# V projection evacuated by the scalar engine with the bias added on GpSimd, router top-2 weighting shifted one step on the vector queue, and the first batch's loads reordered

A Trainium2 kernel in raw Bass, reviewed for correctness before it was run.

## The reference

~~~python
import numpy as np
import jax
import jax.numpy as jnp
def _softmax(x, axis=-1):
    return jax.nn.softmax(x, axis=axis)
def _gelu(x):
    return jax.nn.gelu(x, approximate=True)
def _silu(x):
    return jax.nn.silu(x)
def _sigmoid(x):
    return jax.nn.sigmoid(x)
def _layernorm(x, axis=-1, eps=1e-05):
    m = jnp.mean(x, axis=axis, keepdims=True)
    v = jnp.var(x, axis=axis, keepdims=True)
    return (x - m) / jnp.sqrt(v + eps)
def _scatter_add(tgt, idx, src, axis=0):
    return tgt.at[idx].add(src)
def _segment_sum(src, seg, n):
    return jax.ops.segment_sum(src, seg, n)
kernel_name = 'mk_sandwich_d1_jaxref_r4_c14b80'
def setup_inputs(seed: int=0):
    np.random.seed(seed)
    _w = jnp.asarray
    def _L0_attn_setup():
        import jax, jax.numpy as jnp
        import numpy as np
        D_MODEL = 256
        N_HEADS = 16
        HEAD_DIM = D_MODEL // N_HEADS
        MAX_LEN = 512
        BATCH = 2
        SEQ = 512
        key = jax.random.key(seed)
        ks = jax.random.split(key, 10)
        s = 1.0 / np.sqrt(D_MODEL)
        inp = {'x': jax.random.normal(ks[0], (BATCH, SEQ, D_MODEL), dtype=jnp.float32), 'Wq': jax.random.uniform(ks[1], (D_MODEL, D_MODEL), jnp.float32, -s, s), 'bq': jax.random.uniform(ks[2], (D_MODEL,), jnp.float32, -s, s), 'Wk': jax.random.uniform(ks[3], (D_MODEL, D_MODEL), jnp.float32, -s, s), 'bk': jax.random.uniform(ks[4], (D_MODEL,), jnp.float32, -s, s), 'Wv': jax.random.uniform(ks[5], (D_MODEL, D_MODEL), jnp.float32, -s, s), 'bv': jax.random.uniform(ks[6], (D_MODEL,), jnp.float32, -s, s), 'Wo': jax.random.uniform(ks[7], (D_MODEL, D_MODEL), jnp.float32, -s, s), 'bo': jax.random.uniform(ks[8], (D_MODEL,), jnp.float32, -s, s), 'rel_emb': jax.random.normal(ks[9], (MAX_LEN * 2 - 1, HEAD_DIM), dtype=jnp.float32)}
        return inp
    _L0_attn_in = _L0_attn_setup()
    def _L0_ffn_setup():
        import jax, jax.numpy as jnp
        import numpy as np
        B, S, D = (8, 1024, 256)
        E, R, K = (6, 16, 2)
        key = jax.random.key(seed)
        ks = jax.random.split(key, 9)
        sc = 0.02
        return {'x': jax.random.normal(ks[0], (B, S, D), jnp.float32), 'base_W': jax.random.normal(ks[1], (D, D), jnp.float32) * sc, 'base_b': jax.random.normal(ks[2], (D,), jnp.float32) * sc, 'shared_A': jax.random.normal(ks[3], (R, D), jnp.float32) * sc, 'shared_B': jax.random.normal(ks[4], (D, R), jnp.float32) * sc, 'routed_A': jax.random.normal(ks[5], (E, R, D), jnp.float32) * sc, 'routed_B': jax.random.normal(ks[6], (E, D, R), jnp.float32) * sc, 'router_W': jax.random.normal(ks[7], (E, D), jnp.float32) * sc, 'router_b': jax.random.normal(ks[8], (E,), jnp.float32) * sc}
    _L0_ffn_in = _L0_ffn_setup()
    _d = {'L0_attn_x': _L0_attn_in['x'], 'L0_attn_Wq': _L0_attn_in['Wq'], 'L0_attn_bq': _L0_attn_in['bq'], 'L0_attn_Wk': _L0_attn_in['Wk'], 'L0_attn_bk': _L0_attn_in['bk'], 'L0_attn_Wv': _L0_attn_in['Wv'], 'L0_attn_bv': _L0_attn_in['bv'], 'L0_attn_Wo': _L0_attn_in['Wo'], 'L0_attn_bo': _L0_attn_in['bo'], 'L0_attn_rel_emb': _L0_attn_in['rel_emb'], 'L0_ffn_base_W': _L0_ffn_in['base_W'], 'L0_ffn_base_b': _L0_ffn_in['base_b'], 'L0_ffn_shared_A': _L0_ffn_in['shared_A'], 'L0_ffn_shared_B': _L0_ffn_in['shared_B'], 'L0_ffn_routed_A': _L0_ffn_in['routed_A'], 'L0_ffn_routed_B': _L0_ffn_in['routed_B'], 'L0_ffn_router_W': _L0_ffn_in['router_W'], 'L0_ffn_router_b': _L0_ffn_in['router_b']}
    _x0 = _d['L0_attn_x']
    _d['L0_attn_x'] = jax.random.normal(jax.random.fold_in(jax.random.key(seed), 1), (16, 1024, 256), dtype=_x0.dtype)
    del _x0
    return _d
def reference(L0_attn_x, L0_attn_Wq, L0_attn_bq, L0_attn_Wk, L0_attn_bk, L0_attn_Wv, L0_attn_bv, L0_attn_Wo, L0_attn_bo, L0_attn_rel_emb, L0_ffn_base_W, L0_ffn_base_b, L0_ffn_shared_A, L0_ffn_shared_B, L0_ffn_routed_A, L0_ffn_routed_B, L0_ffn_router_W, L0_ffn_router_b):
    def _L0_attn_ref(x, Wq, bq, Wk, bk, Wv, bv, Wo, bo, rel_emb):
        import jax, jax.numpy as jnp
        import numpy as np
        D_MODEL = 256
        N_HEADS = 16
        HEAD_DIM = D_MODEL // N_HEADS
        MAX_LEN = 512
        BATCH = 2
        SEQ = 512
        B, L, _ = x.shape
        def lin(x, W, b):
            return jnp.einsum('bld,ed->ble', x, W) + b
        def split_heads(t):
            return t.reshape(B, L, N_HEADS, HEAD_DIM).transpose(0, 2, 1, 3)
        q = split_heads(lin(x, Wq, bq))
        k = split_heads(lin(x, Wk, bk))
        v = split_heads(lin(x, Wv, bv))
        r = jnp.arange(L)
        idx = r[None, :] - r[:, None] + (MAX_LEN - 1)
        rel = rel_emb[idx]
        qk = jnp.einsum('bhld,bhrd->bhlr', q, k) / np.sqrt(HEAD_DIM)
        qk = qk + jnp.einsum('bhld,lrd->bhlr', q, rel)
        att = jax.nn.softmax(qk, axis=-1)
        out = jnp.einsum('bhlr,bhrd->bhld', att, v)
        out = out.transpose(0, 2, 1, 3).reshape(B, L, D_MODEL)
        return lin(out, Wo, bo)
    def _L0_ffn_ref(x, base_W, base_b, shared_A, shared_B, routed_A, routed_B, router_W, router_b):
        import jax, jax.numpy as jnp
        import numpy as np
        B, S, D = (8, 1024, 256)
        E, R, K = (6, 16, 2)
        base_out = jax.lax.stop_gradient(jnp.einsum('bsi,oi->bso', x, base_W) + base_b)
        shared_out = jnp.einsum('bsr,or->bso', jnp.einsum('bsi,ri->bsr', x, shared_A), shared_B)
        logits = jnp.einsum('bsi,ei->bse', x, router_W) + router_b
        gate = jax.nn.softmax(logits, axis=-1)
        topk_w, topk_i = jax.lax.top_k(gate, K)
        sparse_w = jnp.sum(jax.nn.one_hot(topk_i, E, dtype=gate.dtype) * topk_w[..., None], axis=-2)
        sparse_w = sparse_w / (jnp.sum(sparse_w, axis=-1, keepdims=True) + 1e-06)
        h = jnp.einsum('bsi,eri->bser', x, routed_A)
        routed_outs = jnp.einsum('bser,eor->bseo', h, routed_B)
        routed_out = jnp.einsum('bseo,bse->bso', routed_outs, sparse_w)
        return base_out + shared_out + routed_out
    x = L0_attn_x
    x = x + _layernorm(_L0_attn_ref(_layernorm(x, axis=-1), L0_attn_Wq, L0_attn_bq, L0_attn_Wk, L0_attn_bk, L0_attn_Wv, L0_attn_bv, L0_attn_Wo, L0_attn_bo, L0_attn_rel_emb), axis=-1)
    x = x + _layernorm(_L0_ffn_ref(_layernorm(x, axis=-1), L0_ffn_base_W, L0_ffn_base_b, L0_ffn_shared_A, L0_ffn_shared_B, L0_ffn_routed_A, L0_ffn_routed_B, L0_ffn_router_W, L0_ffn_router_b), axis=-1)
    return x
_drawn_inputs = setup_inputs
def setup_inputs(seed=0):
    import zlib
    import numpy as np
    out = dict(_drawn_inputs(seed))
    spreads = {}
    factors = {}
    for name, (base, spread) in spreads.items():
        noise = np.random.default_rng([zlib.crc32(name.encode()), seed]).standard_normal(out[name].shape)
        drawn = base * np.exp(spread * noise) if base else spread * noise
        out[name] = jnp.asarray(drawn.astype(out[name].dtype))
    for name, factor in factors.items():
        out[name] = (out[name] * factor).astype(out[name].dtype)
    return out
~~~

## The kernel before

This version passed the check below.

Parts that the change does not touch are left out, as marked.

~~~python
from contextlib import ExitStack
import numpy as np
import concourse.bass as bass
from concourse import mybir
B, L, D = 16, 1024, 256
H, HD = 16, 16
MAX_LEN = 512
NREL = 2 * MAX_LEN - 1
E, R = 6, 16
P = 128
NT = B * L // P
TPB = L // P
JC = L // P
NJP = JC // 2
IW = 32
NI = P // IW
NG = NJP * NI
ROWS = 96
SPLIT = (0, 0, 1)
SPLIT_ST = (0, 1, 0)
TWC = 3 * P
NU = 2 * L
NA = R + E * R
NH = NA + E
EPS = 1e-5
NBUF = 3
def buffer(t, g):
    return (t * NG + g) % NBUF
def sandwich_kernel(nc, x, wqT, bq, wkT, bk, wvT, bv, woT, bo, relT, baseT, base_b,
                    shAT, shBT, roAT, roBT, rtT, rtb, out):
    f32, f16 = mybir.dt.float32, mybir.dt.float16
    ALU = mybir.AluOpType
    ACT = mybir.ActivationFunctionType
    AX = mybir.AxisListType
    qk_s = nc.dram_tensor("qk_s", (2, 2, B + 1, D, L), f16, kind="Internal").ap()
    v_s = nc.dram_tensor("v_s", ((B + 1) * TPB, P, H * 32), f32, kind="Internal").ap()
    t_s = nc.dram_tensor("t_s", (2, HD, NU + 1), f16, kind="Internal").ap()
    tw_s = nc.dram_tensor("tw_s", (ROWS, NU), f16, kind="Internal").ap()
    ctx = ExitStack()
    with ctx:
        def sb(name, shape, dt=f32):
            return ctx.enter_context(nc.sbuf_tensor(name, shape, dt))
        def sem(name):
            return ctx.enter_context(nc.semaphore(name))
# ... lines 45 to 68 left out
        b_qk = sb("b_qk", [P, 4])
        b_v = sb("b_v", [P, D])
        b_o = sb("b_o", [P, D])
        b_base = sb("b_base", [P, D])
        b_rt = sb("b_rt", [P, E])
        relf = sb("relf", [HD, NREL])
        tf = sb("tf", [HD, NU + 1])
        th = sb("th", [HD, NU + 1], f16)
        tl = sb("tl", [HD, NU + 1], f16)
        tw = sb("tw", [ROWS, NJP, TWC], f16)
        ks = sb("ks", [ROWS, H // 2, L], f16)
# ... lines 80 to 91 left out
        nmin = sb("nmin", [P, H])
        dm = sb("dm", [P, NJP, H])
        wst = sb("wst", [P, NJP, H])
        wp = sb("wp", [P, NJP, H, 17])
        osum = sb("osum", [P, H, 17])
        rden = sb("rden", [P, H])
        o = sb("o", [P, H, HD])
        oT = sb("oT", [P, 2, P])
        oT2 = sb("oT2", [P, 2, 2, P], f16)
        xin = sb("xin", [P, D])
        xn = sb("xn", [P, D])
        xT = sb("xT", [P, 2, P])
        xT2 = sb("xT2", [P, 2, 2, P], f16)
        st0 = sb("st0", [P, 6])
        mv0 = sb("mv0", [P, 2])
        ve0 = sb("ve0", [P, 1])
        rs0 = sb("rs0", [P, 1])
        qkf = sb("qkf", [P, 4, P])
        qkb = sb("qkb", [P, 4, P])
        qkh = sb("qkh", [P, 4, P], f16)
        qkl = sb("qkl", [P, 4, P], f16)
        vpad = sb("vpad", [P, H, 32])
        xr = sb("xr", [P, D])
        y0 = sb("y0", [P, D])
        y = sb("y", [P, D])
        yn = sb("yn", [P, D])
        x1 = sb("x1", [P, D])
        x1b = sb("x1b", [P, D])
        xn1 = sb("xn1", [P, D])
        x1T = sb("x1T", [P, 2, P])
        x1T2 = sb("x1T2", [P, 2, 2, P], f16)
        st1 = sb("st1", [P, 6])
        mv1 = sb("mv1", [P, 2])
        ve1 = sb("ve1", [P, 1])
        rs1 = sb("rs1", [P, 1])
        st2 = sb("st2", [P, 6])
        mv2 = sb("mv2", [P, 2])
        ve2 = sb("ve2", [P, 1])
        rs2 = sb("rs2", [P, 1])
        st3 = sb("st3", [P, 6])
        mv3 = sb("mv3", [P, 2])
        ve3 = sb("ve3", [P, 1])
        rs3 = sb("rs3", [P, 1])
# ... lines 135 to 159 left out
        sc = ctx.enter_context(nc.psum_tensor("sc", [P, 6, 512], f32))
        pw = ctx.enter_context(nc.psum_tensor("pw", [P, 512], f32))
        pm = ctx.enter_context(nc.psum_tensor("pm", [P, 512], f32))
# ... lines 163 to 210 left out
        s_eg = sem("s_eg")
        s_hw = sem("s_hw")
        s_hTp = sem("s_hTp")
        s_hT = sem("s_hT")
        s_y2p = sem("s_y2p")
        s_y20 = sem("s_y20")
        s_mv3 = sem("s_mv3")
        s_rs3 = sem("s_rs3")
        s_res = sem("s_res")
        s_out = sem("s_out")
        s_x = sem("s_x")
        s_mv0 = sem("s_mv0")
        s_rs0 = sem("s_rs0")
        s_xn = sem("s_xn")
        s_xTp = sem("s_xTp")
        s_xT = sem("s_xT")
        s_qkp = sem("s_qkp")
        s_qkf = sem("s_qkf")
        s_qks = sem("s_qks")
        s_qkst = sem("s_qkst")
        s_vp = sem("s_vp")
        s_v = sem("s_v")
        s_vst = sem("s_vst")
        s_nmr = sem("s_nmr")
        s_oT2 = sem("s_oT2")
        s_xT2 = sem("s_xT2")
        s_x1T2 = sem("s_x1T2")
        s_hT2 = sem("s_hT2")
        s_y = sem("s_y")
        s_yn = sem("s_yn")
        s_y2 = sem("s_y2")
        s_y2n = sem("s_y2n")
        s_step = sem("s_step")
        N_CONST = 20 * 16
        block = ctx.enter_context(nc.Block())
        def batch_of(t):
            return t // TPB
        assert (NT - 2) % NBUF == 0
        def passes(eng, tile):
            tile(-TPB, 0, att=False, proj=True, a=False, b=False)
            with eng.Fori(1, TPB) as n:
                tile(n - TPB, n, att=False, proj=True, a=False, b=False)
            tile(0, TPB, att=True, proj=True, a=False, b=False, ph=0)
            tile(1, TPB + 1, att=True, proj=True, a=True, b=False, ph=1)
            with nc.Fori(2, NT, NBUF, engines=(eng.engine,), hint_back_edge=True) as t:
                for k in range(NBUF):
                    tile(t + k, t + (k + TPB), att=True, proj=True, a=True, b=True, ph=(2 + k) % NBUF)
            tile(NT, None, att=False, proj=False, a=True, b=True, ph=NT % NBUF)
            tile(NT + 1, None, att=False, proj=False, a=False, b=True)
        @block.sync
        def _(sp):
# ... lines 262 to 274 left out
            for c in range(2):
                const(b_qk[:, c:c + 1], bq[c * P:(c + 1) * P].rearrange("(p a) -> p a", a=1))
                const(b_qk[:, 2 + c:3 + c], bk[c * P:(c + 1) * P].rearrange("(p a) -> p a", a=1))
            for dst, src in ((b_v, bv), (b_o, bo), (b_base, base_b), (b_rt, rtb)):
                const(dst[:, :], src.rearrange("(a n) -> a n", a=1).to_broadcast((P, src.shape[0])))
            const(xin[:, :], x[0:P, :])
# ... lines 281 to 287 left out
            for s in range(2):
                for k, part in enumerate(SPLIT_ST):
                    r = (3 * s + k) * HD
                    sp.dma_start(tw_s[r:r + HD, :], t_s[part, :, 1 - s:1 - s + NU]).then_inc(s_tws, 16)
            sp.wait_ge(s_tws, 6 * 16)
            def load_window(it, jp):
                u = (TPB - 1) * P - it * P + 2 * P * jp
                sp.dma_start(tw[:, jp, :], tw_s[:, bass.ds(u, TWC)] if not isinstance(u, int)
                             else tw_s[:, u:u + TWC]).then_inc(s_tw[jp], 16)
            def load_raw(b, it):
                for s in range(2):
                    for k, part in enumerate(SPLIT):
                        r = (3 * s + k) * HD
                        src = qk_s[part, 0, b].rearrange("(h d) t -> d h t", d=HD)
                        sp.dma_start(raw[r:r + HD, :, :], src[:, :, it * P:it * P + P] if isinstance(it, int)
                                     else src[:, :, bass.ds(it * P, P)]).then_inc(s_raw, 16)
            def load_keys(b, jp):
                for s in range(2):
                    for k, part in enumerate(SPLIT_ST):
# ... lines 307 to 309 left out
                        sp.dma_start(ks[r:r + HD, :, j:j + 2 * P], src[s, :, :, j:j + 2 * P])\
                          .then_inc(s_ks[jp], 16)
            def load_values(b, jp):
                n = b * TPB + 2 * jp
                src = v_s[n:n + 2] if isinstance(n, int) else v_s[bass.ds(n, 2)]
                sp.dma_start(vs[:, 2 * jp:2 * jp + 2, :, :].rearrange("p c h d -> p c (h d)"),
                             src.rearrange("c p f -> p c f")).then_inc(s_vs[jp], 16)
            def after(sem, value):
                sp.wait_ge(sem, value)
                sp.sem_inc(s_step, 1)
            def tile(b, it, att, proj, a, bb, new=False, last=False, end=False, wrap=False, first=False):
                t = b * TPB + it
                n = t + TPB
# ... lines 323 to 343 left out
                if att and not end:
# ... lines 345 to 347 left out
                    if last:
                        load_keys(b + 1, 0)
                if proj:
                    after(s_xn, n + 2)
                    row = it * P if wrap else (n + 2) * P
                    sp.dma_start(xin[:, :], x[row:row + P, :] if isinstance(row, int)
                                 else x[bass.ds(row, P), :]).then_inc(s_x, 16)
                if last and not end:
                    after(s_pv, t * NJP + 1)
                    load_values(b + 1, 0)
                if att and not end:
                    after(s_scores, t * NG + 2 * NI)
                    load_window(nit, 1)
                    if last:
                        load_keys(b + 1, 1)
                if proj:
                    after(s_qks, n + 1)
                    for part, src in ((0, qkh), (1, qkl)):
                        for sel in range(2):
                            dst = qk_s[part, sel, b + 1].rearrange("(c p) t -> p c t", p=P)
                            sp.dma_start(dst[:, :, it * P:it * P + P] if isinstance(it, int)
                                         else dst[:, :, bass.ds(it * P, P)],
                                         src[:, 2 * sel:2 * sel + 2, :]).then_inc(s_qkst, 16)
                if last and not end:
                    after(s_pv, t * NJP + 2)
                    load_values(b + 1, 1)
                if att and not end:
                    after(s_scores, t * NG + 3 * NI)
                    load_window(nit, 2)
                    if last:
                        load_keys(b + 1, 2)
                if proj:
                    after(s_v, n + 1)
                    dst = v_s[n] if isinstance(n, int) else v_s[bass.ds(n, 1)].rearrange("a p f -> (a p) f")
                    sp.dma_start(dst, vpad[:, :, :].rearrange("p h d -> p (h d)")).then_inc(s_vst, 16)
                if last and not end:
                    after(s_pv, t * NJP + 3)
                    load_values(b + 1, 2)
                if bb:
                    after(s_res, t - 1)
                    row = (t - 2) * P
                    sp.dma_start(out[row:row + P, :] if isinstance(row, int)
                                 else out[bass.ds(row, P), :], res[:, :]).then_inc(s_out, 16)
            tile(-1, 0, False, True, False, False)
            with sp.Fori(1, TPB) as it:
                tile(-1, it, False, True, False, False)
            sp.wait_ge(s_qkst, TPB * 64)
            sp.wait_ge(s_vst, TPB * 16)
            load_raw(0, 0)
            for jp in range(NJP):
                load_window(0, jp)
                load_keys(0, jp)
                load_values(0, jp)
            tile(0, 0, True, True, False, False, first=True)
            tile(0, 1, True, True, True, False)
            with sp.Fori(2, TPB - 1) as it:
                tile(0, it, True, True, True, True)
            tile(0, TPB - 1, True, True, True, True, last=True)
            def batch(b, wrap=False, turn=False, end=False):
                tile(b, 0, True, True, True, True, new=True, wrap=wrap)
                with sp.Fori(1, TPB - 1 - turn) as it:
                    tile(b, it, True, True, True, True, wrap=wrap)
                if turn:
                    tile(b, TPB - 2, True, True, True, True, wrap=True)
                tile(b, TPB - 1, True, True, True, True, last=True, end=end, wrap=wrap or turn)
            with sp.Fori(1, B - 2) as b:
                batch(b)
            batch(B - 2, turn=True)
            batch(B - 1, wrap=True, end=True)
            tile(B, 0, False, False, True, True)
            tile(B, 1, False, False, False, True)
            sp.wait_ge(s_out, NT * 16 + 16)
            sp.wait_ge(s_x, (NT + TPB + 1) * 16)
            sp.wait_ge(s_qkst, (NT + TPB) * 64)
            sp.wait_ge(s_vst, (NT + TPB) * 16)
        @block.gpsimd
        def _(pool):
# ... lines 425 to 434 left out
            g.memset(one[:, :], 1.0)
            g.memset(vpad[:, :, :], 1.0)
            g.memset(nmm[:, :, :], 0.0)
            pool.drain()
            def keep(v, op, base, pattern, mult):
                g.affine_select(out=v, in_=v, compare_op=op, fill=0.0, base=base, pattern=pattern,
# ... lines 441 to 452 left out
            keep(tri[:, :, :], ALU.is_gt, 0, [[1, E], [-1, E]], 0)
            pool.drain().then_inc(s_cpool, 1)
            def mask(i):
                src = raw[:, :, i * IW:(i + 1) * IW]
# ... lines 457 to 473 left out
            def tile(t, n, att, proj, a, b, ph=None):
# ... lines 475 to 481 left out
                if b:
                    pool.wait_ge(s_x1T, t - 1)
                    split([flat(x1T2[:, k, :, :]) for k in range(2)], flat(x1T[:, :, :]), s_x1T2)
                    g.tensor_copy(x1b[:, :], x1[:, :])
                if proj:
                    pool.wait_ge(s_xT, n + 1)
                    split([flat(xT2[:, k, :, :]) for k in range(2)], flat(xT[:, :, :]), s_xT2)
                    pool.wait_ge(s_mv0, n + 2)
                    rstd(rs0, mv0, ve0).then_inc(s_rs0, 1)
                if a:
                    pool.wait_ge(s_wst, t)
                    pool.wait_ge(s_part, t * NJP)
                    g.tensor_tensor(wp[:, :, :, :].rearrange("p j h d -> p (j h) d"),
                                    parts[:, :, :, :].rearrange("p j h d -> p (j h) d"),
                                    wst[:, :, :].rearrange("p j (h a) -> p (j h) a", a=1)
                                    .to_broadcast((P, NJP * H, 17)), ALU.mult).then_inc(s_wp, 1)
                    pool.drain()
                    wf = wp[:, :, :, :].rearrange("p j h d -> p (j h d)")
                    o2 = osum2[:, :, :, :].rearrange("p j h d -> p (j h d)")
                    n2 = 2 * H * 17
                    g.tensor_tensor(o2, wf[:, 0:n2], wf[:, n2:2 * n2], ALU.add)
                    pool.drain()
                    g.tensor_tensor(osum[:, :, :].rearrange("p h d -> p (h d)"), o2[:, 0:n2 // 2],
                                    o2[:, n2 // 2:n2], ALU.add).then_inc(s_osum, 1)
                if proj:
                    pool.wait_ge(s_qkf, n + 1)
                    g.tensor_tensor(qkb[:, :, :], qkf[:, :, :],
                                    b_qk[:, :].rearrange("p (e a) -> p e a", a=1).to_broadcast((P, 4, P)), ALU.add)
                    pool.drain()
                    pool.wait_ge(s_qkst, n * 64)
                    split([flat(qkh[:, :, :]), flat(qkl[:, :, :])], flat(qkb[:, :, :]), s_qks)
                if a:
                    pool.wait_ge(s_oT, t)
                    split([flat(oT2[:, k, :, :]) for k in range(2)], flat(oT[:, :, :]), s_oT2)
                if b:
                    pool.wait_ge(s_hT, t - 1)
                    split([hT2[:, 0, :], hT2[:, 1, :]], hT[:, :], s_hT2)
                if a:
                    pool.wait_ge(s_y0, t)
                    g.tensor_tensor(y[:, :], y0[:, :], b_o[:, :], ALU.add).then_inc(s_y, 1)
                if b:
                    pool.wait_ge(s_y20, t - 1)
                    g.tensor_tensor(y2[:, :], y20[:, :], b_base[:, :], ALU.add).then_inc(s_y2, 1)
                if a:
                    pool.wait_ge(s_mv1, t)
                    rstd(rs1, mv1, ve1).then_inc(s_rs1, 1)
                if b:
                    pool.wait_ge(s_mv3, t - 1)
                    rstd(rs3, mv3, ve3).then_inc(s_rs3, 1)
                if a:
                    pool.wait_ge(s_xr, t * 16)
                    pool.wait_ge(s_yn, t)
                    g.tensor_tensor(x1[:, :], yn[:, :], xr[:, :], ALU.add).then_inc(s_x1, 1)
                if att:
                    pool.wait_ge(s_raw, t * 96 + 192)
                    pool.wait_ge(s_scores, t * NG + NG - NI + 1)
# ... lines 538 to 545 left out
                if b:
                    pool.wait_ge(s_y2n, t - 1)
                    pool.wait_ge(s_out, (t - 1) * 16)
                    g.tensor_tensor(res[:, :], y2n[:, :], x1b[:, :], ALU.add).then_inc(s_res, 1)
            pool.wait_ge(s_mv0, 1)
            rstd(rs0, mv0, ve0).then_inc(s_rs0, 1)
            passes(pool, tile)
        @block.tensor
        def _(pe):
            mm = nc.tensor.matmul
            pe.wait_ge(s_const, N_CONST)
            pe.wait_ge(s_cpool, 1)
            pe.wait_ge(s_cdve, 1)
            def scores(g, c, buf):
                jp, i = divmod(g, NI)
# ... lines 561 to 572 left out
            def transpose_max(g_count):
                pe.wait_ge(s_rmax, g_count)
                nc.tensor.transpose(p_max, r2[:, :], ident[:, :]).then_inc(s_maxT, 1)
            def shift(buf, g_count):
                pe.wait_ge(s_nm, g_count)
                for c in range(2):
                    last = mm(sc[:, 2 * buf + c, :], ones16[:, :],
# ... lines 580 to 590 left out
            def transpose_parts(stage):
                pe.wait_ge(s_ot, stage + 1)
                for col in range(4):
                    last = nc.tensor.transpose(pw[:, col * P:(col + 1) * P], ot[:, col, :], ident[:, :])
# ... lines 595 to 607 left out
            def mixed(t, g, att, a, b):
# ... lines 609 to 613 left out
                if g == 0 and b:
                    pe.wait_ge(s_xn1, t - 1)
                    transpose2(p_t, xn1).then_inc(s_x1Tp, 1)
                    return s_x1T, t - 1
                if g == 3 and b:
                    pe.wait_ge(s_x1T2, t - 1)
                    product(p_t[:, 0:NH], *both(x1T2, w_a2)).then_inc(s_hp, 1)
                    return s_hf, t - 1
                if g == 8 and a:
                    pe.wait_ge(s_o, t)
                    transpose2(p_t, o[:, :, :].rearrange("p h d -> p (h d)")).then_inc(s_oTp, 1)
                    return s_oT, t
                if g == 11 and a:
                    pe.wait_ge(s_oT2, t)
                    product(p_t, *both(oT2, w_o2)).then_inc(s_wo, 1)
                    return s_y0, t
                if g == 10 and b:
                    pe.wait_ge(s_hw, t - 1)
                    nc.tensor.transpose(p_n[0:NA, :], hw[:, :], ident[:, :]).then_inc(s_hTp, 1)
                    return s_hT, t - 1
                if g == 12 and b:
                    pe.wait_ge(s_hT2, t - 1)
                    product(p_t, *both(x1T2, w_base2), (lambda i: hT2[:, i, :], lambda j: w_b2[:, j, :]))\
                        .then_inc(s_y2p, 1)
                    return s_y20, t - 1
                return None
            def wide(t, n, g, att, proj, a):
                jp, k = divmod(g, NI)
                if k and (a if jp == 0 else att):
                    pj = (jp - 1) % NJP
                    if k == 1:
                        pe.wait_ge(s_exp, t * NG + g - 1)
                        pe.wait_ge(s_vs[pj], batch_of(t - 1 if jp == 0 else t) * 16 + 16)
                        if proj and jp < 3:
                            pe.wait_ge((s_xT, s_qkf, s_v)[jp], n + 1)
                        else:
                            pe.wait_ge(s_part, t * NJP + jp - 1)
                        pv(pj, 0)
                    elif k == 2:
                        pv(pj, 1).then_inc(s_pv, 1)
                    else:
                        transpose_parts(t * NJP + jp - 1)
                if k == 0 and jp < 3 and proj:
                    if a if jp == 0 else att:
                        pe.wait_ge(s_part, t * NJP + jp - 1)
                    elif jp == 0:
                        pe.wait_ge(s_v, n)
                    if jp == 0:
                        pe.wait_ge(s_xn, n + 1)
                        transpose2(pw[:, 0:2 * P], xn).then_inc(s_xTp, 1)
                    elif jp == 1:
                        pe.wait_ge(s_xT2, n + 1)
                        for m, w in enumerate((w_q2, w_k2)):
                            for e in range(2):
                                last = product(pw[:, (2 * m + e) * P:(2 * m + e + 1) * P],
                                               *both(w, xT2, slice(e * P, (e + 1) * P)))
                        last.then_inc(s_qkp, 1)
                    else:
                        pe.wait_ge(s_qkf, n + 1)
                        product(pw[:, 0:D], *both(xT2, w_v2)).then_inc(s_vp, 1)
            def tile(t, n, att, proj, a, b, ph=None):
                read = None
                for g in range(NG):
                    jp, k = divmod(g, NI)
                    old = a if g == 0 else att
                    if att:
                        if k == 0:
                            pe.wait_ge(s_tw[jp], t * 16 + 16)
                            pe.wait_ge(s_ks[jp], batch_of(t) * 96 + 96)
                        if jp == 0:
                            pe.wait_ge(s_mask, t * NI + k + 1)
                        free = t * NG + g - NBUF + 1
                        if not (isinstance(free, int) and free <= 0):
                            pe.wait_ge(s_exp, free)
                        scores(g, 0, buffer(ph, g))
                    if read is not None:
                        pe.wait_ge(*read)
                    if old:
                        transpose_max(t * NG + g)
# ... lines 693 to 695 left out
                    if wide_first:
                        wide(t, n, g, att, proj, a)
                    if old:
                        pe.wait_ge(s_nmr, t * NG + g)
                    read = mixed(t, g, att, a, b)
                    if not wide_first:
                        wide(t, n, g, att, proj, a)
                    if old:
                        shift(buffer(ph, g - 1), t * NG + g)
            passes(pe, tile)
        @block.scalar
        def _(act):
            A = nc.scalar.activation
            act.wait_ge(s_const, N_CONST)
            act.wait_ge(s_cdve, 1)
            def copy(dst, src):
                return A(dst, src, ACT.Copy)
            def exp(g, buf, count, free):
                jp, i = divmod(g, NI)
                act.wait_ge(s_shift, count)
                if not (isinstance(free, int) and free <= 0):
                    act.wait_ge(s_pv, free)
                A(prob[:, jp % 2, :, :, i * IW:(i + 1) * IW],
                  sc[:, 2 * buf:2 * buf + 2, :].rearrange("p c (h i) -> p c h i", i=IW),
# ... lines 720 to 723 left out
            def tile(t, n, att, proj, a, b, ph=None):
                for g in range(NG):
# ... lines 726 to 729 left out
                    if k == 1 and old:
                        act.wait_ge(s_nmtp, stage + 1)
                        if jp == 1 and a:
                            act.wait_ge(s_dm, t)
                        copy(nmt[:, pj, :], p_n[:, 0:H]).then_inc(s_nmt, 1)
                    if g == 0 and b:
                        act.wait_ge(s_x1Tp, t - 1)
                        copy(x1T[:, :, :].rearrange("p c i -> p (c i)"), p_t).then_inc(s_x1T, 1)
                    if g == 3 and b:
                        act.wait_ge(s_hp, t - 1)
                        copy(hf[:, :], p_t[:, 0:NH]).then_inc(s_hf, 1)
                    if g == 10 and b:
                        act.wait_ge(s_hTp, t - 1)
                        copy(hT[:, :], p_n[0:NA, :]).then_inc(s_hT, 1)
                    if g == 11 and a:
                        act.wait_ge(s_wo, t)
                        copy(y0[:, :], p_t).then_inc(s_y0, 1)
                    if g == 12 and b:
                        act.wait_ge(s_y2p, t - 1)
                        copy(y20[:, :], p_t).then_inc(s_y20, 1)
                    if g == 2 and a:
                        act.wait_ge(s_dm, t)
                        A(wst[:, :, :], dm[:, :, :], ACT.Exp).then_inc(s_wst, 1)
                    if g == 5 and b:
                        act.wait_ge(s_lg, t - 1)
                        A(eg[:, :], lg[:, :], ACT.Exp, bias=nlm[:, 0:1], accum_out=gsum[:, :]).then_inc(s_eg, 1)
                    if k == 2 and old:
                        act.wait_ge(s_pv, stage + 1)
                        copy(ot[:, :, :].rearrange("p c i -> p (c i)"), pw[:, :]).then_inc(s_ot, 1)
                    if k == 3 and old:
                        act.wait_ge(s_ott, stage + 1)
                        if jp == 1 and a:
                            act.wait_ge(s_wp, t)
                        copy(parts[:, pj, :, :],
                             pw[:, :].rearrange("p (h d) -> p h d", d=32)[:, :, 0:17]).then_inc(s_part, 1)
                    if g == 0 and proj:
                        act.wait_ge(s_xTp, n + 1)
                        copy(xT[:, :, :].rearrange("p c i -> p (c i)"), pw[:, 0:2 * P]).then_inc(s_xT, 1)
                    if g == 4 and proj:
                        act.wait_ge(s_qkp, n + 1)
                        act.wait_ge(s_qks, n)
                        copy(qkf[:, :, :].rearrange("p e i -> p (e i)"), pw[:, :]).then_inc(s_qkf, 1)
                    if g == 8 and a:
                        act.wait_ge(s_oTp, t)
                        copy(oT[:, :, :].rearrange("p c i -> p (c i)"), p_t).then_inc(s_oT, 1)
                    if a if g == 0 else att:
                        before(g, t, ph)
            passes(act, tile)
        @block.vector
        def _(dve):
            v = nc.vector
            def stats(st, mv, src):
                v.bn_stats(st[:, :], src)
                dve.drain()
                return v.bn_aggr(mv[:, :], st[:, :])
            def normal(dst, src, mv, rs):
                return v.tensor_scalar(dst, src, mv[:, 0:1], rs[:, 0:1], ALU.subtract, ALU.mult)
            dve.wait_ge(s_const, N_CONST)
            stats(st0, mv0, xin[:, :]).then_inc(s_mv0, 1)
            v.tensor_scalar(w_k[:, :, :], w_k[:, :, :], HD ** -0.5, None, ALU.mult)
            v.tensor_scalar(b_qk[:, 2:4], b_qk[:, 2:4], HD ** -0.5, None, ALU.mult)
            dve.drain()
            weights = ((w_q, w_q2), (w_k, w_k2), (w_v, w_v2), (w_o, w_o2), (w_base, w_base2), (w_a, w_a2))
            for w, w2 in weights:
                v.tensor_copy(w2[:, 0, :, :], w[:, :, :])
            v.tensor_copy(w_b2[:, 0, :], w_b[:, :])
            dve.drain()
            for w, w2 in weights:
                v.tensor_tensor(w2[:, 1, :, :], w[:, :, :], w2[:, 0, :, :], ALU.subtract)
# ... lines 799 to 804 left out
            v.tensor_copy(tf[:, 1 + MAX_LEN + NREL:NU + 1],
                          relf[:, NREL - 1:NREL].to_broadcast((HD, NU - MAX_LEN - NREL)))
            dve.drain()
            v.tensor_copy(th[:, :], tf[:, :]).then_inc(s_tsplit, 1)
            dve.drain()
            v.tensor_tensor(tl[:, :], tf[:, :], th[:, :], ALU.subtract).then_inc(s_tsplit, 1)
            dve.wait_ge(s_cpool, 1)
            def maxima(buf, count):
                dve.wait_ge(s_scores, count)
                v.tensor_reduce(r1[:, :], sc[:, 2 * buf:2 * buf + 2, :].rearrange("p c (h i) -> p (c h) i", i=IW),
                                axis=AX.X, op=ALU.max, apply_transpose=True)
                dve.drain()
                v.tensor_tensor(r2[:, :], r1[:, 0:H], r1[:, H:2 * H], ALU.max).then_inc(s_rmax, 1)
            def spread(g, count):
# ... lines 819 to 826 left out
            def side(g, t, n, proj, a, b):
                if g == 1 and a:
                    dve.wait_ge(s_nmt, t * NJP)
                    v.tensor_reduce(nmin[:, :], nmt[:, :, :].rearrange("p j h -> p h j"), axis=AX.X,
                                    op=ALU.min)
                    dve.drain()
                    v.tensor_tensor(dm[:, :, :], nmin[:, :].rearrange("p (a h) -> p a h", a=1)
                                    .to_broadcast((P, NJP, H)), nmt[:, :, :], ALU.subtract).then_inc(s_dm, 1)
                if g == 2 and proj:
                    dve.wait_ge(s_x, (n + 1) * 16)
                    stats(st0, mv0, xin[:, :]).then_inc(s_mv0, 1)
                if g == 3 and proj:
                    dve.wait_ge(s_rs0, n + 2)
                    dve.wait_ge(s_xTp, n + 1)
                    normal(xn[:, :], xin[:, :], mv0, rs0).then_inc(s_xn, 1)
                if g == 4 and b:
                    dve.wait_ge(s_hf, t - 1)
                    v.tensor_tensor(lg[:, :], hf[:, NA:NH], b_rt[:, :], ALU.add)
                    dve.drain()
                    v.tensor_reduce(nlm[:, :], lg[:, :], axis=AX.X, op=ALU.max, negate=True).then_inc(s_lg, 1)
                if g == 5 and b:
                    dve.wait_ge(s_eg, t - 1)
                    v.reciprocal(rg[:, :], gsum[:, :])
                    dve.drain()
                    v.tensor_scalar(gate[:, :], eg[:, :], rg[:, 0:1], None, ALU.mult)
                    ge = gate[:, :].rearrange("p (e a) -> p e a", a=1).to_broadcast((P, E, E))
                    gf = gate[:, :].rearrange("p (a f) -> p a f", a=1).to_broadcast((P, E, E))
                    dve.drain()
                    v.tensor_tensor(ceq[:, :, :], gf, ge, ALU.is_equal)
                    v.tensor_tensor(cgt[:, :, :], gf, ge, ALU.is_gt)
                if g == 6 and b:
                    dve.drain()
                    v.tensor_tensor(ceqt[:, :, :], ceq[:, :, :], tri[:, :, :], ALU.mult)
                    dve.drain()
                    v.tensor_tensor(cadd[:, :, :], cgt[:, :, :], ceqt[:, :, :], ALU.add)
                    dve.drain()
                    v.tensor_reduce(rank[:, :], cadd[:, :, :], axis=AX.X, op=ALU.add)
                if g == 7 and a:
                    dve.wait_ge(s_osum, t)
                    v.reciprocal(rden[:, :], osum[:, :, 16])
                    dve.drain()
                    v.tensor_tensor(o[:, :, :], osum[:, :, 0:HD], rden[:, :].rearrange("p (h a) -> p h a", a=1)
                                    .to_broadcast((P, H, HD)), ALU.mult).then_inc(s_o, 1)
                if g == 8 and proj:
                    dve.wait_ge(s_vp, n + 1)
                    dve.wait_ge(s_vst, n * 16)
                    v.tensor_tensor(vpad[:, :, 0:HD], pw[:, 0:D].rearrange("p (h d) -> p h d", d=HD),
                                    b_v[:, :].rearrange("p (h d) -> p h d", d=HD), ALU.add).then_inc(s_v, 1)
                if g == 8 and b:
                    dve.drain()
                    v.scalar_tensor_tensor(out=sw[:, :], in0=rank[:, :], scalar=2.0, in1=gate[:, :],
                                           op0=ALU.is_lt, op1=ALU.mult)
                    v.tensor_copy(hw[:, 0:R], hf[:, 0:R])
                    dve.drain()
                    v.tensor_reduce(ssum[:, :], sw[:, :], axis=AX.X, op=ALU.add)
                    dve.drain()
                    v.tensor_scalar(ssume[:, :], ssum[:, :], 1e-6, None, ALU.add)
                if g == 9 and b:
                    dve.drain()
                    v.reciprocal(rss[:, :], ssume[:, :])
                    dve.drain()
                    v.tensor_scalar(swn[:, :], sw[:, :], rss[:, 0:1], None, ALU.mult)
                    dve.drain()
                    v.tensor_tensor(hw[:, R:NA].rearrange("p (e r) -> p e r", r=R),
                                    hf[:, R:NA].rearrange("p (e r) -> p e r", r=R),
                                    swn[:, :].rearrange("p (e a) -> p e a", a=1).to_broadcast((P, E, R)),
                                    ALU.mult).then_inc(s_hw, 1)
                if g == 12 and a:
                    dve.wait_ge(s_y, t)
                    stats(st1, mv1, y[:, :]).then_inc(s_mv1, 1)
                if g == 13 and b:
                    dve.wait_ge(s_y2, t - 1)
                    stats(st3, mv3, y2[:, :]).then_inc(s_mv3, 1)
                if g == 13 and a:
                    dve.wait_ge(s_rs1, t)
# ... lines 902 to 908 left out
                if g == 15 and a:
                    dve.wait_ge(s_rs2, t)
                    normal(xn1[:, :], x1[:, :], mv2, rs2).then_inc(s_xn1, 1)
            def tile(t, n, att, proj, a, b, ph=None):
                for g in range(NG):
                    if a if g == 0 else att:
                        spread((g - 1) % NG, t * NG + g)
                    if att:
                        maxima(buffer(ph, g), t * NG + g + 1)
                    side(g, t, n, proj, a, b)
            passes(dve, tile)
def kernel(**inputs):
# ... lines 921 to 939 left out
    for name, array in laid.items():
        arrays[name] = np.ascontiguousarray(array)
        aps[name] = nc.dram_tensor(name, arrays[name].shape, mybir.dt.from_np(arrays[name].dtype),
                                   kind="ExternalInput").ap()
    out = nc.dram_tensor("out", (B * L, D), mybir.dt.float32, kind="ExternalOutput").ap()
# ... lines 945 to 948 left out
~~~

## The change

The change takes the V-projection evacuation off the busy vector engine. ScalarE copies the product from `pw` into a new SBUF tile `vf`, and GpSimd adds `b_v` into `vpad`, so PE can reuse `pw` as soon as the copy is done. VectorE uses the freed time to start the top-2 selection (`sw` and the shared part of `hw`) at step 7 instead of 8. On the sync queue, the first attention windows are loaded before the projection stores are awaited, and the first keys are requested as soon as their own stores have landed.

~~~diff
--- before.py
+++ after.py
@@ -109,8 +109,9 @@
         qkf = sb("qkf", [P, 4, P])
         qkb = sb("qkb", [P, 4, P])
         qkh = sb("qkh", [P, 4, P], f16)
         qkl = sb("qkl", [P, 4, P], f16)
+        vf = sb("vf", [P, D])
         vpad = sb("vpad", [P, H, 32])
         xr = sb("xr", [P, D])
         y0 = sb("y0", [P, D])
         y = sb("y", [P, D])
@@ -228,8 +229,9 @@
         s_qkf = sem("s_qkf")
         s_qks = sem("s_qks")
         s_qkst = sem("s_qkst")
         s_vp = sem("s_vp")
+        s_vf = sem("s_vf")
         s_v = sem("s_v")
         s_vst = sem("s_vst")
         s_nmr = sem("s_nmr")
         s_oT2 = sem("s_oT2")
@@ -390,13 +392,16 @@
                                  else out[bass.ds(row, P), :], res[:, :]).then_inc(s_out, 16)
             tile(-1, 0, False, True, False, False)
             with sp.Fori(1, TPB) as it:
                 tile(-1, it, False, True, False, False)
-            sp.wait_ge(s_qkst, TPB * 64)
-            sp.wait_ge(s_vst, TPB * 16)
-            load_raw(0, 0)
             for jp in range(NJP):
                 load_window(0, jp)
+            sp.wait_ge(s_qkst, TPB * 64)
+            load_raw(0, 0)
+            load_keys(0, 0)
+            sp.wait_ge(s_vst, TPB * 16)
+            load_values(0, 0)
+            for jp in range(1, NJP):
                 load_keys(0, jp)
                 load_values(0, jp)
             tile(0, 0, True, True, False, False, first=True)
             tile(0, 1, True, True, True, False)
@@ -512,8 +517,13 @@
                     split([flat(qkh[:, :, :]), flat(qkl[:, :, :])], flat(qkb[:, :, :]), s_qks)
                 if a:
                     pool.wait_ge(s_oT, t)
                     split([flat(oT2[:, k, :, :]) for k in range(2)], flat(oT[:, :, :]), s_oT2)
+                if proj:
+                    pool.wait_ge(s_vst, n * 16)
+                    pool.wait_ge(s_vf, n + 1)
+                    g.tensor_tensor(vpad[:, :, 0:HD], vf[:, :].rearrange("p (h d) -> p h d", d=HD),
+                                    b_v[:, :].rearrange("p (h d) -> p h d", d=HD), ALU.add).then_inc(s_v, 1)
                 if b:
                     pool.wait_ge(s_hT, t - 1)
                     split([hT2[:, 0, :], hT2[:, 1, :]], hT[:, :], s_hT2)
                 if a:
@@ -644,9 +654,9 @@
                     if k == 1:
                         pe.wait_ge(s_exp, t * NG + g - 1)
                         pe.wait_ge(s_vs[pj], batch_of(t - 1 if jp == 0 else t) * 16 + 16)
                         if proj and jp < 3:
-                            pe.wait_ge((s_xT, s_qkf, s_v)[jp], n + 1)
+                            pe.wait_ge((s_xT, s_qkf, s_vf)[jp], n + 1)
                         else:
                             pe.wait_ge(s_part, t * NJP + jp - 1)
                         pv(pj, 0)
                     elif k == 2:
@@ -656,9 +666,9 @@
                 if k == 0 and jp < 3 and proj:
                     if a if jp == 0 else att:
                         pe.wait_ge(s_part, t * NJP + jp - 1)
                     elif jp == 0:
-                        pe.wait_ge(s_v, n)
+                        pe.wait_ge(s_vf, n)
                     if jp == 0:
                         pe.wait_ge(s_xn, n + 1)
                         transpose2(pw[:, 0:2 * P], xn).then_inc(s_xTp, 1)
                     elif jp == 1:
@@ -768,8 +778,12 @@
                     if g == 4 and proj:
                         act.wait_ge(s_qkp, n + 1)
                         act.wait_ge(s_qks, n)
                         copy(qkf[:, :, :].rearrange("p e i -> p (e i)"), pw[:, :]).then_inc(s_qkf, 1)
+                    if g == 8 and proj:
+                        act.wait_ge(s_vp, n + 1)
+                        act.wait_ge(s_v, n)
+                        copy(vf[:, :], pw[:, 0:D]).then_inc(s_vf, 1)
                     if g == 8 and a:
                         act.wait_ge(s_oTp, t)
                         copy(oT[:, :, :].rearrange("p c i -> p (c i)"), p_t).then_inc(s_oT, 1)
                     if a if g == 0 else att:
@@ -866,18 +880,13 @@
                     v.reciprocal(rden[:, :], osum[:, :, 16])
                     dve.drain()
                     v.tensor_tensor(o[:, :, :], osum[:, :, 0:HD], rden[:, :].rearrange("p (h a) -> p h a", a=1)
                                     .to_broadcast((P, H, HD)), ALU.mult).then_inc(s_o, 1)
-                if g == 8 and proj:
-                    dve.wait_ge(s_vp, n + 1)
-                    dve.wait_ge(s_vst, n * 16)
-                    v.tensor_tensor(vpad[:, :, 0:HD], pw[:, 0:D].rearrange("p (h d) -> p h d", d=HD),
-                                    b_v[:, :].rearrange("p (h d) -> p h d", d=HD), ALU.add).then_inc(s_v, 1)
-                if g == 8 and b:
-                    dve.drain()
+                if g == 7 and b:
                     v.scalar_tensor_tensor(out=sw[:, :], in0=rank[:, :], scalar=2.0, in1=gate[:, :],
                                            op0=ALU.is_lt, op1=ALU.mult)
                     v.tensor_copy(hw[:, 0:R], hf[:, 0:R])
+                if g == 8 and b:
                     dve.drain()
                     v.tensor_reduce(ssum[:, :], sw[:, :], axis=AX.X, op=ALU.add)
                     dve.drain()
                     v.tensor_scalar(ssume[:, :], ssum[:, :], 1e-6, None, ALU.add)
~~~

## The check

The check is the build for the chip, then a run in the instruction-level simulator with its race detector on. The run must end, and the outputs must be finite and agree with the reference within bounds. The ways it can end:

A. it passes
B. a data race: two accesses to the same memory (SBUF, PSUM or DRAM) that nothing orders, a PSUM bank conflict among them
C. a semaphore race: a wait that different increments can meet, or an increment or clear that is not ordered with a wait and can change what the wait sees
D. deadlock or hang: instructions wait on each other for ever, whether the build finds the cycle, the simulator stops, or the run times out
E. NaN or inf turns up in an output or on the way
F. wrong values: finite, but they differ from the reference by more than the check allows
G. a read of memory that was never written or still holds another tile's data, or an access out of bounds
H. the build refuses the kernel: no space, an operand or instruction that the hardware rules do not allow, or a check of the builder such as low-precision accumulation
I. the chip stops the program with an error

## The review, before the run

**`pw` (PSUM).** PE writes the V product at g=8 and signals `s_vp`. ScalarE waits `s_vp, n + 1` and copies to `vf`. The next PE writer is `pv(pj, 0)` at g=9, which waits `s_vf` at `n + 1`. In the projection-only tiles and in tile 0 it is `transpose2` at g=0, which waits `s_vf, n`. Every reader of `pw` is now ScalarE, and each refill waits for it. Safe.

**`vf`.** ScalarE overwrites it only after `act.wait_ge(s_v, n)`, meaning GpSimd has finished the previous add. GpSimd reads after `s_vf, n + 1`. One increment per tile on each side. Safe.

**`vpad`.** GpSimd waits `s_vst, n * 16`, so the previous store has landed. SP stores after `s_v` reaches `n + 1`. Only one store is in flight, so no other increment can fill the count. The memset to 1.0 is on the same queue with a drain after it. `b_v` is ordered because GpSimd has waited on `s_mv0`, which follows VectorE's `s_const` wait.

**Deadlock.** PE at g=8 issues the `o` transpose and the V product before it waits on `s_oT` at g=9. ScalarE may therefore take `s_vp` before `s_oTp`. GpSimd splits `oT2` before it waits for `vf`, so PE's g=11 wait is fed. `s_hT2` comes after the add, whose inputs are ready from g=8 and the previous tile's store. No cycle.

**SP prologue.** `load_window(0, jp)` needs only `s_tws`, awaited earlier, and `tw` has no earlier user. `load_raw` and `load_keys` follow `s_qkst >= 8*64`. `load_values` follows `s_vst >= 8*16`. Counts per semaphore are unchanged. Safe.

**Space and numerics.** `vf` costs 1 KiB per partition, and one semaphore is added. The fp32 copy then fp32 add is the same arithmetic. GpSimd touches only SBUF.

**Router block on VectorE: the least trusted place.** The old block opened with `if g == 8 and b: dve.drain()` before reading `rank`. The new `if g == 7 and b:` has no drain, and the old one now stands after the `sw` and `hw` writes. `rank` is written by the last instruction of g=6, `v.tensor_reduce(rank[:, :], cadd...)`, with no semaphore. What separates that write from `in0=rank[:, :]` depends on the kind of tile:

- Tiles 2 to NT-1 (`att=True`): `maxima` at g=7 runs before `side` and holds a `dve.drain()`. Ordered.
- Tile NT (`att=False, a=True, b=True`): no `maxima`, but the g=7 `a` block drains after `reciprocal(rden)`. Ordered.
- Tile NT+1 (`att=False, a=False, b=True`): no `spread`, no `maxima`, no `a` block. `tensor_reduce(rank)` is followed directly by `scalar_tensor_tensor(... in0=rank ...)`, with no drain, wait or instruction between them.

Program order is not enough on this engine. The Trainium skill's page "VectorE: DVE Perf Modes" reports that a same-engine read after write with nothing between can see stale data. The rest of the file agrees: g=6 and g=9 open with drains that only the attention-free tiles need. The visible dependent VectorE pairs are separated by a drain or a semaphore chain.

The other moved accesses hold. `gate` was drained in g=5. `hf` was awaited at g=4, and that wait also places the previous transpose of `hw` before the new `hw` write. `sw` to `ssum` keeps the g=8 drain.

The race detector should report `rank` in the last tile. The remaining doubt is whether it models same-queue VectorE hazards, and the care taken with drains suggests it does. A `dve.drain()` at the head of the g=7 block would close it.

Chances: A 8%, B 84%, C 1%, D 2%, E 1%, F 2%, G 1%, H 1%, I 0%.

Forecast: B

## The result

The version failed with a data race.

~~~text
RaceCondition: Single-core race (core 0)
READ(rank) without proper synchronization with prior op WRITE(rank) which is DVE instruction #12327, but this READ is only synchronized with DVE instructions through #12326.
Prior Instruction I-9769 : DVE TensorReduce out=[dt.float32@rank_set:[[6, 128], [1, 6]]] in=[dt.float32@cadd_set:[[36, 128], [6, 6], [1, 6]]] op=AluOpType.add axis=AxisListType.X 
Current Instruction I-9770 : DVE TensorScalarPtr out=[dt.float32@sw_set:[[6, 128], [1, 6]]] in=[dt.float32@rank_set:[[6, 128], [1, 6]], 2, dt.float32@gate_set:[[6, 128], [1, 6]]] op0=AluOpType.is_lt reverse0=False op1=AluOpType.mult reverse1=False apply_transpose=False is_tensor_scalar_addr=False is_scalar_tensor_tensor=True is_tensor_tensor_scan=False negate_second_output=False 
~~~

## The repair

A later version passed the same check. Against the failing version:

~~~diff
--- before.py
+++ after.py
@@ -876,18 +876,19 @@
                     dve.drain()
                     v.tensor_reduce(rank[:, :], cadd[:, :, :], axis=AX.X, op=ALU.add)
                 if g == 7 and a:
                     dve.wait_ge(s_osum, t)
                     v.reciprocal(rden[:, :], osum[:, :, 16])
                     dve.drain()
                     v.tensor_tensor(o[:, :, :], osum[:, :, 0:HD], rden[:, :].rearrange("p (h a) -> p h a", a=1)
                                     .to_broadcast((P, H, HD)), ALU.mult).then_inc(s_o, 1)
                 if g == 7 and b:
+                    dve.drain()
                     v.scalar_tensor_tensor(out=sw[:, :], in0=rank[:, :], scalar=2.0, in1=gate[:, :],
                                            op0=ALU.is_lt, op1=ALU.mult)
                     v.tensor_copy(hw[:, 0:R], hf[:, 0:R])
                 if g == 8 and b:
                     dve.drain()
                     v.tensor_reduce(ssum[:, :], sw[:, :], axis=AX.X, op=ALU.add)
                     dve.drain()
                     v.tensor_scalar(ssume[:, :], ssum[:, :], 1e-6, None, ALU.add)
                 if g == 9 and b:
~~~

## Why

**The fault.** Before the change, the comparison of `rank` stood in the block `if g == 8 and b:`, which opened with `dve.drain()`. The change splits that block. The `scalar_tensor_tensor` that reads `in0=rank[:, :]` and the `hw` copy move up into a new `if g == 7 and b:`, while the drain that opened the old block is dropped. The `dve.drain()` left in `if g == 8 and b:` is the old block's second one, which already stood between the `hw` copy and the `ssum` reduction, so it comes after the read of `rank`.

`rank` is written by the last instruction of the g=6 block, `v.tensor_reduce(rank[:, :], cadd[:, :, :], axis=AX.X, op=ALU.add)`. It carries no `then_inc`, so only a drain, or another synchronisation in between, can order the next reader after it.

**Where it shows.** Three kinds of tile have `b=True`.

- In the `Fori` body `att=True`, so `tile` calls `maxima` before `side` at g=7, and `maxima` contains a `dve.drain()`.
- In `tile(NT, None, att=False, proj=False, a=True, b=True, ...)` the block `if g == 7 and a:` runs first and drains after `v.reciprocal(rden[:, :], osum[:, :, 16])`.
- In `tile(NT + 1, None, att=False, proj=False, a=False, b=True)` neither `spread`, nor `maxima`, nor the `a` block runs. The reduction is followed at once by the comparison.

The message fits the third kind only. The writer is `I-9769`, "DVE TensorReduce" into `rank_set`. The reader is `I-9770`, a "DVE TensorScalarPtr" that takes `rank_set`, 2 and `gate_set` and writes `sw_set`. The names are consecutive; in the other two kinds, instructions are emitted between the pair. The write is "DVE instruction #12327" and the read is ordered only "through #12326". The drain before the reduction covers earlier work and cannot cover the reduction itself.

**The repair.** It adds one line, `dve.drain()`, at the head of `if g == 7 and b:`. The read of `rank` then starts only after the reduction has finished. This is a cure and not a silencer: a drain waits for the engine to go idle, so it creates the missing order. In the other two kinds of tile the line is redundant for `rank`, because a drain already lies between.

The drain at g=8 is still needed. As before the change, it orders the write of `sw` before `v.tensor_reduce(ssum[:, :], sw[:, :], ...)`.

**What has nothing to do with it.** The repair leaves `vf`, `s_vf`, the ScalarE copy, the GpSimd add and the reordered loads on the sync queue as they were, and the later version passed. The `hw` copy beside the comparison reads `hf`, which was awaited at g=4. `gate` is drained in the g=5 block after it is written.

**Not settled.** The failing run stopped at the race, so nothing shows whether its output values would have been wrong. Moving the drain up without keeping one at g=8 was not run; by the code it would leave `sw` to `ssum` unordered in the last two tiles.

## On a chip

Harm is likely: the Trainium skill's page "VectorE: DVE Perf Modes" reports stale reads on trn2 between consecutive VectorE instructions with no semaphore between them, though not for this exact pair. A stale `rank` could select the wrong experts in the last tile, whose output is the final 128 rows, since `row = (t - 2) * P` with t = NT + 1. That outcome was not run on a chip.

## The review in hindsight

The forecast, the cause and the place were all right. The deciding step was to stop treating `tile` as one body and to split it by its flags. With "no `spread`, no `maxima`, no `a` block", the review found the one call in which `tensor_reduce(rank)` and the comparison are adjacent.

The other two kinds of tile hide the fault, because `maxima` or the `rden` block happens to drain between the two. A reading of the steady loop alone would have called the move safe.

The review left one doubt open, whether the detector models hazards within the vector queue. The message settles that it does. The fix it proposed, a `dve.drain()` at the head of the g=7 block, is the line that the repair adds. One detail is inexact: the review says the old opening drain now stands after the `sw` and `hw` writes, but the diff removes that drain, and the one left is the second drain of the old block. The conclusion is unaffected.

## What to carry to other kernels

When instructions move from one step of a hand-scheduled queue to an earlier one, check which drain or wait stood in front of them and whether it moved too. List what each moved instruction reads and find the barrier after the last writer of each. Repeat this for every flag combination with which the body is called, above all the epilogue calls, where work that supplied a barrier by accident is absent. Program order on VectorE does not make a read after a write safe.
